# A change to a kernel

A Trainium2 kernel in raw Bass. Each change is traced through the code before it is run; then its result is given, and at the end why.

## The inputs

From the reference program:

~~~python
kernel_name = 'mk_xattn_ffn_d1_seqx_r2_0ca223'
~~~

The reference program's inputs, by name, type and shape:

~~~text
x: float32 [4, 1024, 1024]
ctx_1024: float32 [4, 1024, 512]
L0_xattn_in_proj_w: float32 [1024, 512]
L0_xattn_conv_w: float32 [1024, 4]
L0_xattn_conv_b: float32 [1024]
L0_xattn_x_proj_w: float32 [64, 1024]
L0_xattn_dt_proj_w: float32 [1024, 32]
L0_xattn_dt_proj_b: float32 [1024]
L0_xattn_A_log: float32 [1024, 16]
L0_xattn_D: float32 [1024]
L0_ffn_W_base: float32 [1024, 1024]
L0_ffn_b_base: float32 [1024]
L0_ffn_W_router: float32 [8, 1024]
L0_ffn_A_w: float32 [8, 8, 1024]
L0_ffn_B_w: float32 [8, 1024, 8]
~~~

## The kernel

This version passes the check below. Parts that the changes do not touch are left out, as marked.

~~~python
import concourse.bass as bass
from concourse import mybir
from collections import namedtuple
from contextlib import ExitStack
B, L, DM, DI, DS, DR = 4, 1024, 512, 1024, 16, 32
P = 128
NE = DI // P
NK = DM // P
NC = 4
H = 512
NEX, RANK = 8, 8
NH = NEX * RANK
NT = B * L // P
NBLK = B * NE
SCALE = 16.0 / RANK
EPS = 1e-5
HUGE = 3.4028234663852886e38
FP32, BF16 = mybir.dt.float32, mybir.dt.bfloat16
ALU = mybir.AluOpType
ACT = mybir.ActivationFunctionType
LOGEXP, SILU, SOFT = "natural_log_exp_and_others", "silu_and_others", "softplus"
LATE = 9
FIRST_SPLITS = 6
FIRST_TAIL = NBLK - LATE
RING, DECAYS, STATES, PRODS, DRIVES = 4, 4, 3, 3, 2
DIAGONALS_AT = {(NBLK - NE - 1, 12): (B - 1, 4), (NBLK - NE, 2): (B - 1, 8), (NBLK - NE, 6): (B - 1, 13)}
DECAY_AT = [(n - 2) % DS for n in range(DS)]
DECAY_AT[12] = DECAY_AT[13] = 10
FRONT = [[(0, 0), (0, 1), (1, 0)], [(1, 1), (2, 0), (2, 1)], [(3, 0), (3, 1)], [(4, 0), (4, 1), (5, 0)],
         [(5, 1), (6, 0), (6, 1)], [(7, 0), (7, 1)], [], []]
def front_halves():
    table = []
    for E in range(NBLK):
        b, r = E // NE, E % NE
        table.append([((b + 1) * NE + c, h) for c, h in FRONT[r]] if b + 1 < B else [])
    return table
HALVES = front_halves()
HALF_INDEX = {u: i for i, u in enumerate(u for row in HALVES for u in row)}
SPREAD_OUT = (((2, 3, 4, 4), (5, 6, 7, 8), (9, 10, 11, 12)), (6, 10, 14), (6, 10, 15))
IN_ONE_GO = (((5,), (8,), (12,)), (7, 10, 14), (7, 10, 15))
IN_TWOS = (((3, 3, 5, 5), (6, 6, 8, 8), (10, 10, 11, 11)), (6, 9, 13), (7, 10, 14))
def front_plan(E):
    if ON_PE[E] and len(HALVES[E]):
        return IN_TWOS
    return SPREAD_OUT if E < LATE and E % NE < NE - 1 else IN_ONE_GO
def gate_at(E):
    if E % NE == NE - 1 and E // NE + 1 < B:
        return (5, 6) if E // NE + 1 in DIAGONALS else (4, 5)
    return ((3, 4) if E < NE else (4, 5)) if ON_PE[E] else (2, 3)
def sizes_at(E):
    if E % NE == NE - 1 and E // NE + 1 < B:
        return (7, 8) if E // NE + 1 in DIAGONALS else (6, 7)
    return ((1, 2) if E < NE else (2, 3)) if ON_PE[E] else (0, 1)
COMPLETE = [[U for U, h in (HALVES[E - 1][2:] if E else []) + HALVES[E][:2] if h == 1] for E in range(NBLK)]
B_ROWS = (1, 3, 6, 8, 11, 14)
DIAGONALS = {0: (3, 5, 8, 10, 13), B - 1: (4, 8, 13)}
ON_PE = [DIAGONALS.get(E // NE, ()) if E else () for E in range(NBLK)]
POOL_ROWS = {0: (1, 6, 11, 14), B - 1: (1, 6, 11, 14)}
ON_POOL = [(1, 6, 14) if E == NE - 1 else POOL_ROWS[E // NE] if ON_PE[E] else tuple(n for n in B_ROWS if n != 8 or len(HALVES[E]) > 1) for E in range(NBLK)]
P_STEPS = [(E, n) for E in range(NBLK) for n in ON_POOL[E]]
K_STEPS = [(E, n) for E in range(NBLK) for n in ON_PE[E]]
R_STEPS = [(E, n) for E in range(NBLK) for n in range(DS) if n not in ON_POOL[E]]
D_STEPS = [s for s in R_STEPS if s not in K_STEPS]
FIRST_PIECE = 2
PIECES = [range(len(DIAGONALS[0]) * 4 * i // (DS - FIRST_PIECE), len(DIAGONALS[0]) * 4 * (i + 1) // (DS - FIRST_PIECE))
          for i in range(DS - FIRST_PIECE)]
P_INDEX = {s: i for i, s in enumerate(P_STEPS)}
K_INDEX = {s: i for i, s in enumerate(K_STEPS)}
R_INDEX = {s: i for i, s in enumerate(R_STEPS)}
D_INDEX = {s: i for i, s in enumerate(D_STEPS)}
P_BEFORE = [sum(len(ON_POOL[e]) for e in range(E)) for E in range(NBLK + 1)]
K_BEFORE = [sum(len(ON_PE[e]) for e in range(E)) for E in range(NBLK + 1)]
R_BEFORE = [DS * E - P_BEFORE[E] for E in range(NBLK + 1)]
D_BEFORE = [R_BEFORE[E] - K_BEFORE[E] for E in range(NBLK + 1)]
T_BEFORE = [sum(bool(ON_PE[e]) for e in range(E)) for E in range(NBLK + 1)]
SPREAD = tuple(n for n in range(DS) if any(s[1] == n for s in D_STEPS))
Places = namedtuple("Places", "turned routed gates masks sums xnT")
def after(engine, semaphore, count):
    if count <= 0:
        return
    engine.wait_ge(semaphore, count)
def half(h):
    return slice(h * H, (h + 1) * H)
def program(nc, t_in, out):
    u_d, yy_d = (nc.dram_tensor(name, (B, DI, L), FP32, kind="Internal").ap() for name in ("u_d", "yy_d"))
    bc_d = nc.dram_tensor("bc_d", (B, 2 * DS, L), FP32, kind="Internal").ap()
    x_rows, u_rows, yy_tiles, out_tiles = (
        dram.rearrange("b (k p) l -> (b k) p l", p=P) for dram in (t_in["x"], u_d, yy_d, out))
    with ExitStack() as stack:
        def sb(name, shape, dt=FP32):
            return stack.enter_context(nc.sbuf_tensor(name, shape, dt))
        def sem(name):
            return stack.enter_context(nc.semaphore(name))
# ... lines 94 to 98 left out
        conv = sb("conv", [P, 2, L])
# ... lines 100 to 117 left out
        w_o = sb("w_o", [P, NE, DI])
# ... lines 119 to 130 left out
        row = [stack.enter_context(nc.psum_tensor(f"row{i}", [P, L], FP32)) for i in range(2)]
        y_ps = stack.enter_context(nc.psum_tensor("y_ps", [P, L], FP32))
        bank_a = stack.enter_context(nc.psum_tensor("bank_a", [P, H], FP32))
        bank_b = stack.enter_context(nc.psum_tensor("bank_b", [P, H], FP32))
        NHX = NH + NEX
# ... lines 136 to 140 left out
        def alone_at(j):
            return alone[(j - FIRST_TAIL) % 2]
# ... lines 143 to 161 left out
        first_split = sem("first_split")
        b_turned, bT_ready, diagonal_ready, du_turned, duT_ready = (sem(n) for n in (
            "b_turned", "bT_ready", "diagonal_ready", "du_turned", "duT_ready"))
        dt_ready, v_copied, delta_ready, du_ready = (sem(n) for n in ("dt_ready", "v_copied", "delta_ready", "du_ready"))
        gsum_ready, gmean_ready, gsq_ready, glnvar_ready, grstd_ready, gbias_ready, sz_ready, gate_turned, gate_copied = (
            sem(n) for n in ("gsum_ready", "gmean_ready", "gsq_ready", "glnvar_ready", "grstd_ready", "gbias_ready",
                             "sz_ready", "gate_turned", "gate_copied"))
        a_step, skip_ready, skip_used, b_ready, pool_drive, dve_drive, decay_ready, scan_done, prod_ready, summed, yy_ready = (
            sem(n) for n in ("a_step", "skip_ready", "skip_used", "b_ready", "pool_drive", "dve_drive", "decay_ready",
                             "scan_done", "prod_ready", "summed", "yy_ready"))
        x1_tail = sem("x1_tail")
# ... lines 173 to 180 left out
        def scan_of(step):
            return step[0] * DS + step[1] + 1
        def x1_place(j):
            if j <= FIRST_TAIL:
                return x1[:, j % 2, :]
            return ctx[:, j - FIRST_TAIL - 1, :] if j <= FIRST_TAIL + NK else c_rows[:, j - FIRST_TAIL - 1 - NK, :]
        def yy_place(j):
            k = j - FIRST_TAIL - 1
            return b_rows[:, k, :] if k < len(B_ROWS) else drive_rows[:, k - len(B_ROWS), :]
        def front_bank(E, i):
            return bank_a if front_plan(E) is not IN_ONE_GO and i != 1 else bank_b
        def diagonal(b, n):
            if b == 0:
                return w_o[:, DIAGONALS[0].index(n), :]
            return (b_rows[:, 1, :], b_rows[:, 3, :], conv[:, 0, :])[DIAGONALS[b].index(n)]
        def duT(E):
            return w_o[:, len(DIAGONALS[0]), :] if E < NE else conv[:, 1, :]
        def du_bank(E, h):
            return bank_a if E < NE and h == 1 else bank_b
        def diagonals_before(b, n):
            return (DIAGONALS[b].index(n) + 1 if n is not None else 0) + (len(DIAGONALS[0]) if b else 0)
        block = stack.enter_context(nc.Block())
        @block.sync
        def _(sp):
            def load_ctx(b, k):
                if b == 1:
                    sp.wait_ge(x0_ready, NE)
                elif b > 1:
                    sp.wait_ge(us_used, (b - 1) * 2 * NE)
                sp.dma_start(ctx[:, k, :], t_in["ctx"][b, :, k, :]).then_inc(ctx_in[k], 16)
            def load_w_in(U):
                if U >= 2:
                    if U - 2 < NE:
                        sp.wait_ge(x0_ready, U - 1)
                    else:
                        sp.wait_ge(x_ready, HALF_INDEX[U - 2, 1] + 1)
                sp.dma_start(w_in[:, U % 2, :, :], t_in["w_in"][U % NE]).then_inc(w_in_in[U % 2], 16)
            def load_xrow(E):
                after(sp, gate_turned, 2 * E)
                sp.dma_start(xrow[:, :], x_rows[E]).then_inc(xrow_in, 16)
            def store_u(U):
                sp.wait_ge(u_ready, U + 1)
                sp.dma_start(u_rows[U], decay[:, U % DECAYS, :] if U < NE else conv[:, U % 2, :]).then_inc(u_out[U % 2], 16)
            def load_us(b, s):
                if s == 0:
                    for i in range(2):
                        sp.wait_ge(u_out[i], 16 * (b + 1) * (NE // 2))
                    sp.wait_ge(x_ready, HALF_INDEX[b * NE + NE - 1, 1] + 1)
                after(sp, us_used, (b - 1) * 2 * NE + s - NE + 1)
                h, c = s // NE, s % NE
                sp.dma_start(ctx[:, c // 2, half(c % 2)], u_rows[b * NE + c][:, half(h)]).then_inc(us_in[c], 16)
            def load_u_again(E):
                sp.wait_ge(u_out[E % 2], 16 * (E // 2 + 1))
                after(sp, skip_used, E)
                sp.dma_start(skip[:, :], u_rows[E]).then_inc(u_again_in, 16)
            def store_bc(b):
                sp.wait_ge(xd_copied, 2 * b + 2)
                sp.dma_start(bc_d[b], xd[0:2 * DS, :]).then_inc(bc_out, 16)
            def load_c(q):
                if q >= NBLK * DS:
                    return
                b, n = q // (NE * DS), q % DS
                sp.wait_ge(bc_out, 16 * (b + 1))
                after(sp, prod_ready, q - RING + 1)
                sp.dma_start(c_rows[:, q % RING, :], bc_d[b, DS + n:DS + n + 1, :].to_broadcast([P, L])).then_inc(c_in[q % RING], 16)
            def load_b(b, i):
                sp.wait_ge(bc_out, 16 * (b + 1))
                if (b * NE, B_ROWS[i]) not in P_INDEX:
                    return
                last = max([0] + [P_INDEX[s] + 1 for s in P_STEPS if s[0] < b * NE and s[1] == B_ROWS[i]])
                after(sp, pool_drive, last)
                sp.dma_start(b_rows[:, i, :], bc_d[b, B_ROWS[i]:B_ROWS[i] + 1, :].to_broadcast([P, L])).then_inc(b_in[i], 16)
            def store_yy(E):
                b, e = E // NE, E % NE
                sp.wait_ge(yy_ready, E + 1)
                sp.dma_start(yy_d[b, :, e * P:(e + 1) * P].rearrange("(k p) c -> p k c", p=P),
                             yy[:, :].rearrange("p (k c) -> p k c", c=P)).then_inc(yy_out, 16)
            def load_x(j):
                if j <= FIRST_TAIL:
                    after(sp, x1_ready, 16 * j)
                    for h in range(2):
                        after(sp, res_out[h], 16 * (j - 1))
                elif j <= FIRST_TAIL + NK:
                    sp.wait_ge(us_used, (B - 1) * 2 * NE)
                else:
                    sp.wait_ge(prod_ready, NBLK * DS)
                sp.dma_start(x1_place(j), x_rows[j]).then_inc(x_in if j <= FIRST_TAIL else x_tail[j - FIRST_TAIL - 1], 16)
            def load_yy(j, stored):
                sp.wait_ge(yy_out, 16 * stored)
                sp.wait_ge(scan_done, NBLK * DS)
                sp.dma_start(yy_place(j), yy_tiles[j]).then_inc(yy_tail[j - FIRST_TAIL - 1], 16)
            def store_half(j, h):
                sp.wait_ge(res_ready, 2 * j + h + 1)
                sp.dma_start(out_tiles[j][:, half(h)], x1_place(j)[:, half(h)]).then_inc(res_out[h], 16)
# ... lines 275 to 297 left out
            for i in range(1, RING - 1):
                load_c(i)
            for i in range(2, len(B_ROWS)):
                load_b(0, i)
            def section(E, m):
                b, r, j = E // NE, E % NE, E - LATE
                load_c(E * DS + m + RING - 1)
                last = r == NE - 1 and b + 1 < B
                if last:
                    if m == 4:
                        store_bc(b + 1)
                    for i, n in enumerate(B_ROWS):
                        if m == max(n + 1, 6 + i):
                            load_b(b + 1, i)
                if E == 1 and m == 0:
                    sp.dma_start(w_ra[:, :, :], t_in["w_ra"]).then_inc(dense_in, 16)
                if E == NE and m in range(DS - NE, DS):
                    if m == DS - NE:
                        sp.wait_ge(b_ready, R_INDEX[K_STEPS[K_BEFORE[NE] - 1]] + 1)
                    sp.dma_start(w_o[:, m - (DS - NE), :], t_in["w_o"][:, m - (DS - NE), :]).then_inc(dense_in, 16)
                if m == 2 and j >= 1:
                    store_half(j - 1, 1)
                if m == 3:
                    if E:
                        store_yy(E - 1)
                    if j >= -1:
                        load_x(j + 1)
                if m == (5 if gate_at(E) != (2, 3) else 4) and E + 1 < NBLK:
                    load_xrow(E + 1)
                if m == 7 and E + 1 < NBLK:
                    load_u_again(E + 1)
                for i, at in enumerate((7, 10, 14)):
                    if m == at and len(HALVES[E]) > i and HALVES[E][i][1] == 1 and HALVES[E][i][0] + 2 < NBLK:
                        load_w_in(HALVES[E][i][0] + 2)
                if m == 13:
                    for U in COMPLETE[E]:
# ... lines 334 to 366 left out
        def _(pe):
            freed = [None]
            freed_a = [None]
            def take_bank_a():
                if freed_a[0] is not None:
                    pe.wait_ge(*freed_a[0])
            def take_bank_b():
                if freed[0] is not None:
                    pe.wait_ge(*freed[0])
            def project(E, i, ks):
                U, h = HALVES[E][i]
# ... lines 378 to 393 left out
            def dt_half(E, h):
                take_bank_b()
                pe.wait_ge(xd_copied, 2 * (E // NE) + h + 1)
                nc.tensor.matmul(bank_b[:, :], w_bdt[96:96 + DR, E % NE * P:(E % NE + 1) * P], xd[96:96 + DR, half(h)],
                                 start=True, stop=True).then_inc(dt_ready, 1)
                freed[0] = v_copied, 2 * E + h - 1
            def turn_gate(E, h):
                take_bank_b()
                if h == 0:
                    pe.wait_ge(sz_ready, E + 1)
                for c in range(NE // 2):
                    last = nc.tensor.transpose(bank_b[:, c * P:(c + 1) * P], xrow[:, h * H + c * P:h * H + (c + 1) * P], ident[:, :])
                last.then_inc(gate_turned, 1)
                freed[0] = gate_copied, 2 * E + h + 1
            def reduce_u(b, h, cs):
                if 0 in cs:
                    take_bank_b()
                for c in cs:
                    pe.wait_ge(us_in[c], 16 * (2 * (b - 1) + h + 1))
                    last = nc.tensor.matmul(bank_b[:, :], w_x[:, c, :], ctx[:, c // 2, half(c % 2)], start=(c == 0), stop=(c == NE - 1))
                    last.then_inc(us_used, 1)
                if NE - 1 in cs:
                    freed[0] = xd_copied, 2 * b + h + 1
            def spread(E, n):
                q = E * DS + n
                if E == 0 and n == 0:
                    pe.wait_ge(first_split, FIRST_SPLITS)
                elif n == 0 and E % NE == 0:
                    pe.wait_ge(split_done, E // NE)
                after(pe, scan_done, q - 1)
                for h in range(2):
                    last = nc.tensor.matmul(row[n % 2][:, half(h)], sel[:, SPREAD.index(n), :], parts[:, E // NE % 2, half(h)], start=True, stop=True)
                last.then_inc(b_ready, 1)
            def turn_b(b, bank):
                if b == 0:
                    take_bank_a()
                else:
                    take_bank_b()
                pe.wait_ge(xd_copied, 2 * b + 2)
                for c in range(NE):
                    last = nc.tensor.transpose(bank[:, c * 2 * DS:(c + 1) * 2 * DS], xd[0:2 * DS, c * P:(c + 1) * P], ident[0:2 * DS, 0:2 * DS])
                last.then_inc(b_turned, 1)
                (freed_a if b == 0 else freed)[0] = bT_ready, 1 if b == 0 else 2
            def turn_du(E, h):
                bank = du_bank(E, h)
                if bank is bank_a:
                    take_bank_a()
                else:
                    take_bank_b()
                if h == 0:
                    pe.wait_ge(du_ready, E + 1)
                for c in range(NE // 2):
                    last = nc.tensor.transpose(bank[:, c * P:(c + 1) * P], du[:, E % 2, h * H + c * P:h * H + (c + 1) * P], ident[:, :])
                last.then_inc(du_turned, 1)
                (freed_a if bank is bank_a else freed)[0] = duT_ready, 2 * T_BEFORE[E] + h + 1
            def times_b(E, n):
                b, q = E // NE, E * DS + n
                pe.wait_ge(diagonal_ready, diagonals_before(b, n))
                pe.wait_ge(duT_ready, 2 * T_BEFORE[E] + 2)
                pe.wait_ge(scan_done, q - 1)
                for c in range(NE):
                    at = slice(c * P, (c + 1) * P)
                    last = nc.tensor.matmul(row[n % 2][:, at], duT(E)[:, at], diagonal(b, n)[:, at], start=True, stop=True)
                last.then_inc(b_ready, 1)
            def turn_into_y(source, first, last_one):
                for i in range(NE):
                    last = nc.tensor.matmul(y_ps[:, i * P:(i + 1) * P], source[:, i * P:(i + 1) * P], ident[:, :],
                                            start=(first and i % (H // P) == 0), stop=last_one, is_transpose=True, skip_group_check=True)
                return last
            def add_skip(E):
                pe.wait_ge(skip_ready, E + 1)
                turn_into_y(skip, False, False).then_inc(skip_used, 1)
            def add_up(q):
                E, n = q // DS, q % DS
                if n == 0:
                    after(pe, yy_ready, E)
                pe.wait_ge(prod_ready, q + 1)
                turn_into_y(prod[:, q % PRODS, :], n == 0, n == DS - 1).then_inc(summed, 1)
# ... lines 472 to 486 left out
            def route(j, at):
                pe.wait_ge(xnT_ready, 2 * j + 2)
                after(pe, hl_ready, j)
                for k in range(NE):
                    last = nc.tensor.matmul(at.routed, at.xnT[:, k, :], w_ra[:, k, :], start=(k == 0), stop=(k == NE - 1))
                last.then_inc(ra_ready, 1)
            def product(j, h, ks, at, single):
                if 0 in ks and single:
                    if h == 0:
                        pe.wait_ge(hl_ready, j + 1)
                    else:
                        pe.wait_ge(res_ready, 2 * j + 1)
                elif 0 in ks:
                    pe.wait_ge(res_ready, 2 * j if j == FIRST_TAIL else 2 * j - 1 + h)
                for k in ks:
                    nc.tensor.matmul(at.sums[h][:, :], at.xnT[:, k, :], w_o[:, k, half(h)], start=(k == 0), stop=False)
            def turn_gates(j, at, single):
                pe.wait_ge(g_ready, j + 1)
                if single:
                    take_bank_b()
                nc.tensor.transpose(at.gates, g[:, :], ident[:, :]).then_inc(g_turned, 1)
                freed[0] = gT_ready, j + 1
            def experts(j, h, at):
                pe.wait_ge(gT_ready, j + 1)
                nc.tensor.matmul(at.sums[h][:, :], gT[:, :], w_bdt[0:NH + 1, half(h)], start=False, stop=True).then_inc(o_ready, 1)
            def project_first(c):
                after(pe, first_done, c - 1)
                pe.wait_ge(w_in_in[c % 2], 16 * (c // 2 + 1))
                for k in range(NK):
                    if c == 0:
                        pe.wait_ge(ctx_in[k], 16)
                    for h in range(2):
                        last = nc.tensor.matmul(row[c % 2][:, half(h)], w_in[:, c % 2, k, :], ctx[:, k, half(h)],
                                                start=(k == 0), stop=(k == NK - 1), skip_group_check=True)
                last.then_inc(x0_ready, 1)
            def project_end():
                c = NE - 1
                pe.wait_ge(first_done, c - 1)
                pe.wait_ge(w_in_in[c % 2], 16 * (c // 2 + 1))
                for h in range(2):
                    for k in range(NK):
                        last = nc.tensor.matmul(row[c % 2][:, half(h)], w_in[:, c % 2, k, :], ctx[:, k, half(h)],
                                                start=(k == 0), stop=(k == NK - 1), skip_group_check=True)
                    last.then_inc(x0_ready if h else end_x, 1)
            def reduce_end(h):
                c = NE - 1
                if h == 0:
                    pe.wait_ge(end_u, 1)
                else:
                    pe.wait_ge(u_ready, NE)
                nc.tensor.matmul(y_ps[:, half(h)], w_x[:, c, :], decay[:, c % DECAYS, half(h)], start=False, stop=True,
                                 skip_group_check=True).then_inc(u_used if h else end_used, 1)
            def reduce_first(c):
                pe.wait_ge(u_ready, c + 1)
                for h in range(2):
                    last = nc.tensor.matmul(y_ps[:, half(h)], w_x[:, c, :], decay[:, c % DECAYS, half(h)], start=(c == 0), stop=False,
                                            skip_group_check=True)
                last.then_inc(u_used, 1)
# ... lines 545 to 564 left out
            def section(E, m):
# ... lines 566 to 591 left out
                if r == NE - 2 and b + 1 < B and 5 <= m <= 8:
                    if ON_PE[E]:
                        cs = {6: range(3), 7: range(3, 5), 8: range(5, NE)}.get(m, ())
                    else:
                        cs = range(2 * (m - 5), 2 * (m - 5) + 2)
                    reduce_u(b + 1, 0, cs)
                if dense:
                    at = (6, 8, 9, 10) if ON_PE[E] else (6, 7, 9, 10)
                    if m in at:
                        k = 2 * at.index(m)
                        product(j, 0, [k, k + 1], beside, True)
                    if m == 11:
# ... lines 604 to 606 left out
                for i, at in enumerate(front_plan(E)[0]):
                    if m in at and len(HALVES[E]) > i and m >= 9:
                        project(E, i, [k for k in range(NK) if at[k % len(at)] == m])
                if dense:
                    if m >= 13:
                        product(j, 1, range(2 * (m - 13), NE if m == 15 else 2 * (m - 13) + 2), beside, True)
                    if m == 15:
                        experts(j, 1, beside)
                if q >= 2 and m != 2:
                    if m == 3:
                        add_up(q - 3)
                    add_up(q - 2)
                if m == 6:
                    add_skip(E)
                if m == 15 and E + 1 < NBLK and ON_PE[E + 1]:
                    turn_du(E + 1, 0)
                    if E + 1 < NE:
                        turn_du(E + 1, 1)
                if m == 0 and E >= NE and ON_PE[E]:
                    turn_du(E, 1)
            for E in range(NBLK):
                for m in range(DS):
                    section(E, m)
            add_up(NBLK * DS - 2)
            add_up(NBLK * DS - 1)
            pe.wait_ge(scan_done, NBLK * DS)
            for i in range(2):
                turn(FIRST_TAIL, i, alone_at(FIRST_TAIL), False)
            route(FIRST_TAIL, alone_at(FIRST_TAIL))
            for j in range(FIRST_TAIL, NT):
                here, then, more = alone_at(j), alone_at(j + 1), j + 1 < NT
# ... lines 638 to 650 left out
        def _(act):
            def table(name):
                nc.scalar.preload_act_table_set(name)
            def gate_sum(E):
                act.wait_ge(xrow_in, 16 * (E + 1))
                after(act, gmean_ready, E)
                nc.scalar.activation(xrow[:, :], xrow[:, :], ACT.Copy, accum_out=gsum[:, :]).then_inc(gsum_ready, 1)
                act.wait_ge(gsum_ready, E + 1)
                after(act, gbias_ready, E)
                nc.scalar.activation(gmean[:, :], gsum[:, :], ACT.Copy, scale=-1.0 / DI).then_inc(gmean_ready, 1)
            def gate_squares(E):
                act.wait_ge(gmean_ready, E + 1)
                after(act, dve_drive, D_BEFORE[max(E - 1, 0)])
                after(act, pool_drive, P_BEFORE[max(E - 1, 0)])
                after(act, glnvar_ready, E)
                nc.scalar.activation(du[:, E % 2, :], xrow[:, :], ACT.Square, bias=gmean[:, :], accum_out=gsq[:, :]).then_inc(gsq_ready, 1)
            def gate_scale(E):
                act.wait_ge(gsq_ready, E + 1)
                after(act, grstd_ready, E)
                nc.scalar.activation(glnvar[:, :], gsq[:, :], ACT.Ln, bias=eps[:, :], scale=1.0 / DI).then_inc(glnvar_ready, 1)
                act.wait_ge(glnvar_ready, E + 1)
                after(act, sz_ready, E)
                nc.scalar.activation(grstd[:, :], glnvar[:, :], ACT.Exp, scale=-0.5).then_inc(grstd_ready, 1)
                act.wait_ge(grstd_ready, E + 1)
                nc.scalar.activation(gbias[:, :], gmean[:, :], ACT.Copy, scale=grstd[:, :]).then_inc(gbias_ready, 1)
            def gate_rows(E):
                act.wait_ge(gbias_ready, E + 1)
                nc.scalar.activation(xrow[:, :], xrow[:, :], ACT.Silu, bias=gbias[:, :], scale=grstd[:, :]).then_inc(sz_ready, 1)
            def take_gate(E, h):
                act.wait_ge(gate_turned, 2 * E + h + 1)
                after(act, yy_ready, E)
                nc.scalar.activation(gate[:, half(h)], bank_b[:, :], ACT.Copy).then_inc(gate_copied, 1)
            def take_v(E, h):
                act.wait_ge(dt_ready, 2 * E + h + 1)
                after(act, du_ready, E - 1)
                nc.scalar.activation(delta[:, E % 2, half(h)], bank_b[:, :], ACT.Identity,
                                     bias=ch[:, E % NE, NC + 1:NC + 2]).then_inc(v_copied, 1)
            def soften(E):
                if E:
                    act.wait_ge(v_copied, 2 * E)
                    nc.scalar.activation(delta[:, E % 2, :], delta[:, E % 2, :], ACT.Softplus).then_inc(delta_ready, 1)
                else:
                    for h in range(2):
                        act.wait_ge(dt_ready, h + 1)
                        last = nc.scalar.activation(delta[:, 0, half(h)], row[0][:, half(h)], ACT.Softplus, bias=ch[:, 0, NC + 1:NC + 2])
                    last.then_inc(delta_ready, 1)
# ... lines 697 to 715 left out
            def finish_u(U):
                if U >= NE:
                    act.wait_ge(conv_done, HALF_INDEX[U, 1] + 1)
                    u = conv[:, U % 2, :]
                else:
                    act.wait_ge(first_done, U + 1)
                    u = decay[:, U % DECAYS, :]
                nc.scalar.activation(u, u, ACT.Silu).then_inc(u_ready, 1)
            def take_xd(b, h):
# ... lines 725 to 729 left out
                else:
# ... lines 731 to 733 left out
                    after(act, split_rest2, b - 1)
                source = y_ps[:, half(h)] if b == 0 else bank_b[:, :]
                nc.scalar.activation(xd[:, half(h)], source, ACT.Copy).then_inc(xd_copied, 1)
            def split_first(b):
                act.wait_ge(xd_copied, 2 * b + 2)
                after(act, b_ready, R_BEFORE[(b - 1) * NE])
                nc.scalar.activation(parts[:, b % 2, :], xd[0:96, :], ACT.Copy).then_inc(split_high, 1)
            def split_second(b):
                act.wait_ge(split_rest, b)
                for p in (32, 64):
                    last = nc.scalar.activation(parts[p:p + 32, b % 2, :], xd[p:p + 32, :], ACT.Copy)
                last.then_inc(split_mid, 1)
            def split_third(b):
                act.wait_ge(split_rest2, b)
                nc.scalar.activation(parts[64:96, b % 2, :], xd[64:96, :], ACT.Copy).then_inc(split_done, 1)
            def take_bT(b, bank):
                act.wait_ge(b_turned, 1 if b == 0 else 2)
                if b:
                    act.wait_ge(diagonal_ready, len(DIAGONALS[0]))
                nc.scalar.activation(bT[:, :, :], bank[:, 0:NE * 2 * DS], ACT.Copy).then_inc(bT_ready, 1)
            def make_diagonal(b, n, cs):
                act.wait_ge(bT_ready, 1 if b == 0 else 2)
                if b and 0 in cs:
                    act.wait_ge(u_out[0], 16 * NBLK // 2)
                    act.wait_ge(pool_drive, P_BEFORE[b * NE])
                for c in cs:
                    last = nc.scalar.activation(diagonal(b, n)[:, c * P:(c + 1) * P], ident[:, :], ACT.Copy, scale=bT[:, c, n:n + 1])
                if NE - 1 in cs:
                    last.then_inc(diagonal_ready, 1)
            def take_du(E, h):
                act.wait_ge(du_turned, 2 * T_BEFORE[E] + h + 1)
                if T_BEFORE[E]:
                    act.wait_ge(b_ready, R_INDEX[K_STEPS[K_BEFORE[E] - 1]] + 1)
                if E == (B - 1) * NE:
                    act.wait_ge(u_out[1], 16 * NBLK // 2)
                nc.scalar.activation(duT(E)[:, half(h)], du_bank(E, h)[:, :], ACT.Copy).then_inc(duT_ready, 1)
            def make_decay(E, n):
                q = E * DS + n
                if n == 0:
                    act.wait_ge(delta_ready, E + 1)
                if (E, n) in P_INDEX:
                    after(act, scan_done, q - 1)
                    to = row[n % 2]
                else:
                    i = R_INDEX[E, n]
                    if i >= DECAYS:
                        act.wait_ge(scan_done, scan_of(R_STEPS[i - DECAYS]))
# ... lines 781 to 784 left out
            def scale_skip(E):
                act.wait_ge(du_ready, E + 1)
                nc.scalar.activation(skip[:, :], skip[:, :], ACT.Copy, scale=a[:, E % NE, DS:DS + 1]).then_inc(skip_ready, 1)
            def row_sum(j):
                if j <= FIRST_TAIL:
                    act.wait_ge(x1_ready, 16 * (j + 1))
                else:
                    act.wait_ge(x1_tail, 2 * (j - FIRST_TAIL))
                after(act, xn_turned, 2 * j)
                after(act, nmean_ready, j)
                nc.scalar.activation(xn[:, :], x1_place(j), ACT.Copy, accum_out=rowsum[:, :]).then_inc(rowsum_ready, 1)
                act.wait_ge(rowsum_ready, j + 1)
                after(act, xn_ready, j)
                nc.scalar.activation(nmean[:, :], rowsum[:, :], ACT.Copy, scale=-1.0 / DI).then_inc(nmean_ready, 1)
            def squares(j):
                act.wait_ge(nmean_ready, j + 1)
                nc.scalar.activation(xn[:, :], x1_place(j), ACT.Square, bias=nmean[:, :], accum_out=sumsq[:, :]).then_inc(sumsq_ready, 1)
            def inverse_std(j):
                act.wait_ge(sumsq_ready, j + 1)
                nc.scalar.activation(lnvar[:, :], sumsq[:, :], ACT.Ln, bias=eps[:, :], scale=1.0 / DI).then_inc(lnvar_ready, 1)
                act.wait_ge(lnvar_ready, j + 1)
                nc.scalar.activation(rstd[:, :], lnvar[:, :], ACT.Exp, scale=-0.5).then_inc(rstd_ready, 1)
                act.wait_ge(rstd_ready, j + 1)
                nc.scalar.activation(nbias[:, :], nmean[:, :], ACT.Copy, scale=rstd[:, :]).then_inc(nbias_ready, 1)
            def normalise(j):
                act.wait_ge(nbias_ready, j + 1)
                nc.scalar.activation(xn[:, :], x1_place(j), ACT.Identity, bias=nbias[:, :], scale=rstd[:, :]).then_inc(xn_ready, 1)
            def take_turned(j, i, at, single):
                act.wait_ge(xn_turned, 2 * j + i + 1)
                if not single:
                    act.wait_ge(o_ready, 2 * j if j == FIRST_TAIL else 2 * j - 2)
                k = (NE // 2) * i
                nc.scalar.activation(at.xnT[:, k:k + NE // 2, :], at.turned[i][:, :], ACT.Copy).then_inc(xnT_ready, 1)
            def take_routing(j, at):
                act.wait_ge(ra_ready, j + 1)
                after(act, g_ready, j)
                nc.scalar.activation(hl[:, 0:NHX], at.routed, ACT.Copy).then_inc(hl_ready, 1)
            def exp_gap(j):
                act.wait_ge(top_ready, j + 1)
                after(act, mask_ready, j)
                nc.scalar.activation(egap[:, :], top[:, 0:1], ACT.Exp, bias=top[:, 1:2], scale=-1.0).then_inc(egap_ready, 1)
                act.wait_ge(egap_ready, j + 1)
                after(act, gate1_ready, j)
                nc.scalar.activation(esum[:, :], egap[:, :], ACT.Identity, bias=unit[:, :], scale=1.0 / SCALE).then_inc(esum_ready, 1)
            def take_gates(j, at):
                act.wait_ge(g_turned, j + 1)
                nc.scalar.activation(gT[:, :], at.gates, ACT.Copy).then_inc(gT_ready, 1)
            def begin_first(c):
                act.wait_ge(x0_ready, c + 1)
                if c >= DECAYS:
                    act.wait_ge(u_used, c - DECAYS + 1)
                    act.wait_ge(u_out[c % 2], 16 * ((c - DECAYS) // 2 + 1))
                nc.scalar.activation(decay[:, c % DECAYS, :], row[c % 2][:, :], ACT.Identity, bias=ch[:, c, NC:NC + 1],
                                     scale=ch[:, c, NC - 1:NC]).then_inc(first_begun, 1)
            def begin_end(h):
                c = NE - 1
                if h == 0:
                    act.wait_ge(end_x, 1)
                    act.wait_ge(u_used, c - DECAYS + 1)
                    act.wait_ge(u_out[c % 2], 16 * ((c - DECAYS) // 2 + 1))
                else:
                    act.wait_ge(x0_ready, NE)
                nc.scalar.activation(decay[:, c % DECAYS, half(h)], row[c % 2][:, half(h)], ACT.Identity, bias=ch[:, c, NC:NC + 1],
                                     scale=ch[:, c, NC - 1:NC]).then_inc(end_begun, 1)
            def finish_end(h):
                act.wait_ge(end_done, h + 1)
                u = decay[:, (NE - 1) % DECAYS, half(h)]
                nc.scalar.activation(u, u, ACT.Silu).then_inc(u_ready if h else end_u, 1)
# ... lines 853 to 881 left out
            def section(E, m):
                b, r, j = E // NE, E % NE, E - LATE
                dense = j >= 0
                for i, at in enumerate(front_plan(E)[1]):
                    if m == at and len(HALVES[E]) > i:
                        begin_conv(E, i)
                if (E, m + 1) in P_INDEX:
                    make_decay(E, m + 1)
                for n in range(DS):
                    step = (E if n >= 2 else E + 1, n)
                    if DECAY_AT[n] == m and step in R_INDEX:
                        make_decay(*step)
                if m == 0:
                    scale_skip(E)
                if m == 0 and ON_PE[E]:
                    take_du(E, 0)
                if m == (0 if E < NE else 1) and ON_PE[E]:
                    take_du(E, 1)
                if dense and m == 7:
                    exp_gap(j)
                last = r == NE - 1 and b + 1 < B
                if not last and m - 1 in sizes_at(E) and E + 1 < NBLK:
                    take_v(E + 1, sizes_at(E).index(m - 1))
                if last and m == 4:
                    take_xd(b + 1, 1)
                    split_first(b + 1)
                if last and b + 1 in DIAGONALS and m == 5:
                    take_bT(b + 1, bank_b)
                if E == 0 and m == 1:
                    take_bT(0, bank_a)
                if dense and m in (3, 4):
                    take_turned(j, m - 3, beside, True)
                if m - 1 in gate_at(E):
                    take_gate(E, gate_at(E).index(m - 1))
                if last and m - 1 in sizes_at(E):
                    take_v(E + 1, sizes_at(E).index(m - 1))
                if last and m == 7:
                    split_second(b + 1)
# ... lines 920 to 979 left out
        def _(dve):
# ... lines 981 to 984 left out
            def taps_first(c):
                dve.wait_ge(first_begun, c + 1)
                for back in range(1, NC):
                    if back > 1:
                        dve.wait_ge(first_step, c * (NC - 2) + back - 1)
                    nc.vector.scalar_tensor_tensor(decay[:, c % DECAYS, back:], row[c % 2][:, 0:L - back], ch[:, c, NC - 1 - back:NC - back],
                                                   decay[:, c % DECAYS, back:], ALU.mult, ALU.add).then_inc(first_step if back < NC - 1 else first_done, 1)
            def taps_end(h):
                c = NE - 1
                dve.wait_ge(end_begun, h + 1)
                for back in range(1, NC):
                    if back > 1:
                        dve.wait_ge(end_step, h * (NC - 2) + back - 1)
                    first = H if h else back
                    to = decay[:, c % DECAYS, first:half(h).stop]
                    nc.vector.scalar_tensor_tensor(to, row[c % 2][:, first - back:half(h).stop - back], ch[:, c, NC - 1 - back:NC - back],
                                                   to, ALU.mult, ALU.add).then_inc(end_step if back < NC - 1 else end_done, 1)
            def taps(E, i):
                U, h = HALVES[E][i]
                c, k, bank = U % NE, HALF_INDEX[U, h], front_bank(E, i)
                dve.wait_ge(conv_begun, k + 1)
                for back in range(1, NC):
                    if back > 1:
                        dve.wait_ge(conv_step, k * (NC - 2) + back - 1)
                    end = min(h * H + H + back, L)
                    to = conv[:, U % 2, h * H + back:end]
                    nc.vector.scalar_tensor_tensor(to, bank[:, 0:end - h * H - back], ch[:, c, NC - 1 - back:NC - back],
                                                   to, ALU.mult, ALU.add).then_inc(conv_step if back < NC - 1 else conv_done, 1)
            def drive(E, n):
                if n == 0:
                    dve.wait_ge(du_ready, E + 1)
                dve.wait_ge(b_ready, R_INDEX[E, n] + 1)
                nc.vector.tensor_tensor(row[n % 2][:, :], du[:, E % 2, :], row[n % 2][:, :], ALU.mult).then_inc(dve_drive, 1)
            def scan(E, n):
# ... lines 1019 to 1023 left out
                else:
                    i = R_INDEX[E, n]
                    if (E, n) in K_INDEX:
                        dve.wait_ge(b_ready, i + 1)
                    else:
                        dve.wait_ge(dve_drive, D_INDEX[E, n] + 1)
# ... lines 1030 to 1033 left out
            def gated_y(E):
                dve.wait_ge(summed, E * DS + DS)
                dve.wait_ge(gate_copied, 2 * E + 2)
                after(dve, yy_out, E * 16)
                nc.vector.tensor_tensor(yy[:, :], gate[:, :], y_ps[:, :], ALU.mult).then_inc(yy_ready, 1)
            def largest(j):
                dve.wait_ge(hl_ready, j + 1)
                after(dve, egap_ready, j)
                nc.vector.memset(pause[:, :], 0.0)
                nc.vector.max(top[:, :], hl[:, NH:NHX]).then_inc(top_ready, 1)
                dve.wait_ge(top_ready, j + 1)
                nc.vector.memset(top[:, 2:], -HUGE).then_inc(rest_masked, 1)
                dve.wait_ge(consts_set, 4)
                dve.wait_ge(rest_masked, j + 1)
                nc.vector.match_replace(left[:, :], top[:, :], hl[:, NH:], HUGE).then_inc(left_ready, 1)
            def first_gate(j):
                dve.wait_ge(esum_ready, j + 1)
                nc.vector.reciprocal(gate1[:, :], esum[:, :]).then_inc(gate1_ready, 1)
# ... lines 1052 to 1066 left out
            def add_residual(j, h, at):
                dve.wait_ge(o_ready, 2 * j + h + 1)
                x = x1_place(j)[:, half(h)]
                nc.vector.tensor_tensor(x, x, at.sums[h][:, :], ALU.add).then_inc(res_ready, 1)
# ... lines 1071 to 1087 left out
            def section(E, m):
# ... lines 1089 to 1101 left out
                if dense and m == 10:
                    if r == NE - 2 and b + 1 < B:
                        dve.wait_ge(xd_copied, 2 * (b + 1) + 1)
                    elif len(HALVES[E]) > 1:
                        dve.wait_ge(conv_done, HALF_INDEX[HALVES[E][1]] + 1)
                    elif r == NE - 1 and b + 1 < B:
                        dve.wait_ge(v_copied, 2 * (E + 1))
# ... lines 1109 to 1121 left out
            def choose(j):
                largest(j)
                first_gate(j)
                gates(j, alone_at(j))
# ... lines 1126 to 1132 left out
        def _(pool):
            def make_du(E):
                pool.wait_ge(delta_ready, E + 1)
                pool.wait_ge(u_again_in, 16 * (E + 1))
                after(pool, dve_drive, D_BEFORE[max(E - 1, 0)])
                after(pool, du_turned, 2 * T_BEFORE[max(E - 1, 0)])
                nc.gpsimd.tensor_tensor(du[:, E % 2, :], delta[:, E % 2, :], skip[:, :], ALU.mult).then_inc(du_ready, 1)
            def drive(E, n):
                i, k = P_INDEX[E, n], B_ROWS.index(n)
                if n == B_ROWS[0]:
                    pool.wait_ge(du_ready, E + 1)
                pool.wait_ge(b_in[k], 16 * (E // NE + 1))
                if i >= DRIVES:
                    pool.wait_ge(scan_done, scan_of(P_STEPS[i - DRIVES]))
                nc.gpsimd.tensor_tensor(drive_rows[:, i % DRIVES, :], du[:, E % 2, :], b_rows[:, k, :], ALU.mult).then_inc(pool_drive, 1)
            def product(q):
                pool.wait_ge(c_in[q % RING], 16 * (q // RING + 1))
                pool.wait_ge(scan_done, q + 1)
                after(pool, summed, q - PRODS + 1)
                nc.gpsimd.tensor_tensor(prod[:, q % PRODS, :], state[:, q % STATES, :], c_rows[:, q % RING, :], ALU.mult).then_inc(prod_ready, 1)
            def add_x(j, h):
                if h == 0:
                    pool.wait_ge(x_tail[j - FIRST_TAIL - 1], 16)
                    pool.wait_ge(yy_tail[j - FIRST_TAIL - 1], 16)
                x = x1_place(j)[:, half(h)]
                nc.gpsimd.tensor_tensor(x, x, yy_place(j)[:, half(h)], ALU.add).then_inc(x1_tail, 1)
            def add_yy(j, stored):
                pool.wait_ge(x_in, 16 * (j + 1))
                pool.wait_ge(yy_out, 16 * stored)
                nc.gpsimd.dma_start(x1_place(j), yy_tiles[j], accum_op=ALU.add).then_inc(x1_ready, 16)
            def split_rest_of(b, first):
                if first:
                    pool.wait_ge(split_high, b)
                    pool.wait_ge(bc_out, 16 * (b + 1))
                    if b in DIAGONALS:
                        pool.wait_ge(b_turned, 2)
                else:
                    pool.wait_ge(split_mid, b)
                nc.gpsimd.tensor_tensor(xd[0:96, :], xd[0:96, :], parts[:, b % 2, :], ALU.subtract).then_inc(split_rest if first else split_rest2, 1)
            make_du(0)
            drive(0, B_ROWS[0])
            def section(E, m):
                b, r, j = E // NE, E % NE, E - LATE
                step = (E + (m + 2) // DS, (m + 2) % DS)
                if step in P_INDEX:
                    drive(*step)
                product(E * DS + m)
                if j >= -1 and m == 6:
                    add_yy(j + 1, E if r == 0 else E - 1)
                if r == NE - 1 and b + 1 < B and m in (6, 8):
                    split_rest_of(b + 1, m == 6)
                if m == 12 and E + 1 < NBLK:
                    make_du(E + 1)
            for E in range(NBLK):
                for m in range(DS):
                    section(E, m)
            for j in range(FIRST_TAIL + 1, NT):
                for h in range(2):
                    add_x(j, h)
def kernel(**inputs):
# ... lines 1193 to 1197 left out
    bc = w_x[DR:]
    pick = np.zeros((96, len(SPREAD), P), np.float32)
    for k, n in enumerate(SPREAD):
        pick[n::32, k, :] = 1.0
    def by_partition(columns):
        return columns.reshape(NE, P, -1).transpose(1, 0, 2)
# ... lines 1204 to 1223 left out
    for name, a in arrays.items():
        arrays[name] = a = np.ascontiguousarray(a)
        t[name] = nc.dram_tensor(f"in_{name}", a.shape, mybir.dt.from_np(a.dtype), kind="ExternalInput").ap()
    out = nc.dram_tensor("out", (B, L, DI), FP32, kind="ExternalOutput").ap()
# ... lines 1228 to 1231 left out
~~~

## The check

Each version is built for the chip and then run in the instruction-level simulator with its race detector on. The run must end, and the outputs must be finite and agree with the reference within bounds. A version can fail by a data race, a semaphore race, a deadlock, NaN or inf, wrong values, a read of memory that it has not written, or a refusal by the build. The simulator fills memory that was never written with NaN and refuses most reads of bytes that still belong to an earlier tile.

## Change 1, to the kernel above

~~~diff
--- before.py
+++ after.py
@@ -23,7 +23,8 @@
 FIRST_SPLITS = 6
 FIRST_TAIL = NBLK - LATE
 RING, DECAYS, STATES, PRODS, DRIVES = 4, 4, 3, 3, 2
-DIAGONALS_AT = {(NBLK - NE - 1, 12): (B - 1, 4), (NBLK - NE, 2): (B - 1, 8), (NBLK - NE, 6): (B - 1, 13)}
+DIAGONALS_AT = {(NE - 1, 12): (1, 3), (NE - 1, 14): (1, 5), (NE, 3): (1, 8),
+                (NBLK - NE - 1, 12): (B - 1, 4), (NBLK - NE, 2): (B - 1, 8), (NBLK - NE, 6): (B - 1, 13)}
 DECAY_AT = [(n - 2) % DS for n in range(DS)]
 DECAY_AT[12] = DECAY_AT[13] = 10
 FRONT = [[(0, 0), (0, 1), (1, 0)], [(1, 1), (2, 0), (2, 1)], [(3, 0), (3, 1)], [(4, 0), (4, 1), (5, 0)],
@@ -46,17 +47,18 @@
 def gate_at(E):
     if E % NE == NE - 1 and E // NE + 1 < B:
         return (5, 6) if E // NE + 1 in DIAGONALS else (4, 5)
-    return ((3, 4) if E < NE else (4, 5)) if ON_PE[E] else (2, 3)
+    return ((3, 4) if E <= NE else (4, 5)) if ON_PE[E] else (2, 3)
 def sizes_at(E):
     if E % NE == NE - 1 and E // NE + 1 < B:
         return (7, 8) if E // NE + 1 in DIAGONALS else (6, 7)
-    return ((1, 2) if E < NE else (2, 3)) if ON_PE[E] else (0, 1)
+    return ((1, 2) if E <= NE else (2, 3)) if ON_PE[E] else (0, 1)
 COMPLETE = [[U for U, h in (HALVES[E - 1][2:] if E else []) + HALVES[E][:2] if h == 1] for E in range(NBLK)]
 B_ROWS = (1, 3, 6, 8, 11, 14)
-DIAGONALS = {0: (3, 5, 8, 10, 13), B - 1: (4, 8, 13)}
-ON_PE = [DIAGONALS.get(E // NE, ()) if E else () for E in range(NBLK)]
-POOL_ROWS = {0: (1, 6, 11, 14), B - 1: (1, 6, 11, 14)}
-ON_POOL = [(1, 6, 14) if E == NE - 1 else POOL_ROWS[E // NE] if ON_PE[E] else tuple(n for n in B_ROWS if n != 8 or len(HALVES[E]) > 1) for E in range(NBLK)]
+DIAGONALS = {0: (3, 5, 8, 10, 13), 1: (3, 5, 8), B - 1: (4, 8, 13)}
+FEWER = {**{E: () for E in range(NE + 1, 2 * NE)}, 0: (), NE - 2: (3, 5, 13), NE - 1: (5, 8, 10, 13)}
+ON_PE = [FEWER.get(E, DIAGONALS.get(E // NE, ())) for E in range(NBLK)]
+POOL_ROWS = {0: (1, 6, 11, 14), 1: (1, 6, 11, 14), B - 1: (1, 6, 11, 14)}
+ON_POOL = [(1, 14) if E == NE - 1 else (1, 6, 14) if E == NE - 2 else POOL_ROWS[E // NE] if ON_PE[E] else tuple(n for n in B_ROWS if n != 8 or len(HALVES[E]) > 1) for E in range(NBLK)]
 P_STEPS = [(E, n) for E in range(NBLK) for n in ON_POOL[E]]
 K_STEPS = [(E, n) for E in range(NBLK) for n in ON_PE[E]]
 R_STEPS = [(E, n) for E in range(NBLK) for n in range(DS) if n not in ON_POOL[E]]
@@ -190,15 +192,17 @@
         def front_bank(E, i):
             return bank_a if front_plan(E) is not IN_ONE_GO and i != 1 else bank_b
         def diagonal(b, n):
-            if b == 0:
-                return w_o[:, DIAGONALS[0].index(n), :]
+            if b < B - 1:
+                return w_o[:, DIAGONALS[b].index(n), :]
             return (b_rows[:, 1, :], b_rows[:, 3, :], conv[:, 0, :])[DIAGONALS[b].index(n)]
         def duT(E):
-            return w_o[:, len(DIAGONALS[0]), :] if E < NE else conv[:, 1, :]
+            return w_o[:, len(DIAGONALS[0]), :] if E <= NE else conv[:, 1, :]
         def du_bank(E, h):
-            return bank_a if E < NE and h == 1 else bank_b
+            return bank_a if E <= NE and h == 1 else bank_b
         def diagonals_before(b, n):
-            return (DIAGONALS[b].index(n) + 1 if n is not None else 0) + (len(DIAGONALS[0]) if b else 0)
+            return DIAGONALS[b].index(n) + 1 + sum(len(DIAGONALS[e]) for e in DIAGONALS if e < b)
+        def batches_turned(b):
+            return sum(e <= b for e in DIAGONALS)
         block = stack.enter_context(nc.Block())
         @block.sync
         def _(sp):
@@ -313,7 +317,7 @@
                     sp.dma_start(w_ra[:, :, :], t_in["w_ra"]).then_inc(dense_in, 16)
                 if E == NE and m in range(DS - NE, DS):
                     if m == DS - NE:
-                        sp.wait_ge(b_ready, R_INDEX[K_STEPS[K_BEFORE[NE] - 1]] + 1)
+                        sp.wait_ge(b_ready, R_INDEX[K_STEPS[K_BEFORE[NE + 1] - 1]] + 1)
                     sp.dma_start(w_o[:, m - (DS - NE), :], t_in["w_o"][:, m - (DS - NE), :]).then_inc(dense_in, 16)
                 if m == 2 and j >= 1:
                     store_half(j - 1, 1)
@@ -433,7 +437,7 @@
                 for c in range(NE):
                     last = nc.tensor.transpose(bank[:, c * 2 * DS:(c + 1) * 2 * DS], xd[0:2 * DS, c * P:(c + 1) * P], ident[0:2 * DS, 0:2 * DS])
                 last.then_inc(b_turned, 1)
-                (freed_a if b == 0 else freed)[0] = bT_ready, 1 if b == 0 else 2
+                (freed_a if b == 0 else freed)[0] = bT_ready, batches_turned(b)
             def turn_du(E, h):
                 bank = du_bank(E, h)
                 if bank is bank_a:
@@ -620,9 +624,9 @@
                     add_skip(E)
                 if m == 15 and E + 1 < NBLK and ON_PE[E + 1]:
                     turn_du(E + 1, 0)
-                    if E + 1 < NE:
+                    if E + 1 <= NE:
                         turn_du(E + 1, 1)
-                if m == 0 and E >= NE and ON_PE[E]:
+                if m == 0 and E > NE and ON_PE[E]:
                     turn_du(E, 1)
             for E in range(NBLK):
                 for m in range(DS):
@@ -747,13 +751,15 @@
                 act.wait_ge(split_rest2, b)
                 nc.scalar.activation(parts[64:96, b % 2, :], xd[64:96, :], ACT.Copy).then_inc(split_done, 1)
             def take_bT(b, bank):
-                act.wait_ge(b_turned, 1 if b == 0 else 2)
+                act.wait_ge(b_turned, batches_turned(b))
                 if b:
-                    act.wait_ge(diagonal_ready, len(DIAGONALS[0]))
+                    act.wait_ge(diagonal_ready, diagonals_before(b, DIAGONALS[b][0]) - 1)
                 nc.scalar.activation(bT[:, :, :], bank[:, 0:NE * 2 * DS], ACT.Copy).then_inc(bT_ready, 1)
             def make_diagonal(b, n, cs):
-                act.wait_ge(bT_ready, 1 if b == 0 else 2)
-                if b and 0 in cs:
+                act.wait_ge(bT_ready, batches_turned(b))
+                if b == 1 and 0 in cs:
+                    act.wait_ge(b_ready, R_INDEX[NE - 1, 8] + 1)
+                if b == B - 1 and 0 in cs:
                     act.wait_ge(u_out[0], 16 * NBLK // 2)
                     act.wait_ge(pool_drive, P_BEFORE[b * NE])
                 for c in cs:
@@ -895,7 +901,7 @@
                     scale_skip(E)
                 if m == 0 and ON_PE[E]:
                     take_du(E, 0)
-                if m == (0 if E < NE else 1) and ON_PE[E]:
+                if m == (0 if E <= NE else 1) and ON_PE[E]:
                     take_du(E, 1)
                 if dense and m == 7:
                     exp_gap(j)
@@ -1165,7 +1171,7 @@
                     pool.wait_ge(split_high, b)
                     pool.wait_ge(bc_out, 16 * (b + 1))
                     if b in DIAGONALS:
-                        pool.wait_ge(b_turned, 2)
+                        pool.wait_ge(b_turned, batches_turned(b))
                 else:
                     pool.wait_ge(split_mid, b)
                 nc.gpsimd.tensor_tensor(xd[0:96, :], xd[0:96, :], parts[:, b % 2, :], ALU.subtract).then_inc(split_rest if first else split_rest2, 1)
~~~

### Trace

1. Hunks in order.
 - DIAGONALS_AT gains (7,12):(1,3), (7,14):(1,5), (8,3):(1,8). These are times for ACT to write batch 1 diagonals.
 - gate_at and sizes_at use `E <= NE`, so E=8 takes batch 0's slots.
 - DIAGONALS gains 1:(3,5,8). FEWER empties ON_PE for E=9..15 and E=0, and gives E=6 (3,5,13) and E=7 (5,8,10,13). POOL_ROWS gains 1. ON_POOL[7]=(1,14), ON_POOL[6]=(1,6,14). All step indices move.
 - diagonal, duT, du_bank: batch 1 uses w_o slots 0..2, duT(8) is w_o slot 5, and half 1 of E=8 goes through bank_a. diagonals_before sums earlier batches, and batches_turned is new.
 - SP: the w_o load at E=8 waits b_ready for the last step of K_BEFORE[9].
 - turn_b, take_bT, split_rest_of: counts become batches_turned(b).
 - PE turn_du and ACT take_du: `<= NE` for E=8.
 - make_diagonal: b=1 waits b_ready for (7,8); b=3 keeps its old waits.

2. Derived tables. FEWER has no key 8, so ON_PE[8]=(3,5,8) and ON_POOL[8]=POOL_ROWS[1]=(1,6,11,14). For E=9, FEWER gives (), which is falsy, so ON_POOL[9] comes from B_ROWS. HALVES[9] is batch 1, r=1, with three halves, so 8 stays: ON_POOL[9]=(1,3,6,8,11,14). Batch 1 therefore has differing Pool rows within one batch, and the same happens in batch 0 at E=1. In batch 0 the first block E=0 has all six rows; in batch 1 the first block has four and a later one has six.

3. Diagonal counts. batches_turned(0), (1), (3) are 1, 2, 3. diagonals_before(1,3)=1+5=6, (1,5) gives 7, (1,8) gives 8, (3,4) gives 9. take_bT(1) waits diagonal_ready at 5 and take_bT(3) at 8, so bT is not overwritten before the earlier batch's diagonals are complete. times_b(8,8) waits for 8, and the third ACT diagonal, started at (8,3), supplies it. The counts agree.

4. Can ACT overwrite w_o slots 0..2 while batch 0 still reads them? Slot 0 (n=3) is last read at (6,3), slot 1 (n=5) at (7,5), slot 2 (n=8) at (7,8). make_diagonal waits `R_INDEX[NE - 1, 8] + 1`; (7,8) is not in ON_POOL[7], so the key exists. PE increments b_ready on the matmuls themselves, and the Trainium skill's TensorE page states that matmuls complete in program order, so the wait covers all three reads. Closed.

5. duT slot 5 at E=8: take_du(8) has T_BEFORE[8]=7 and waits b_ready for K_STEPS[K_BEFORE[8]-1]=(7,13), the last reader of duT(7). du_turned and duT_ready at 15 and 16 follow from 2*7+h+1. PE issues both turns at (7,15), in bank_b and bank_a; `freed_a` becomes duT_ready 16. HALVES[7] is empty, so no front half uses bank_a in E=7, and E=8's first use comes later under IN_TWOS at m=3. The printed lines order this; project itself is partly left out.

6. The w_o load at E=8, m=8 waits for K_STEPS[K_BEFORE[9]-1]=(8,8). That PE step followed all batch 1 diagonal writes by diagonal_ready 8, and duT(8) as well. PE's (8,8) does not need any SP work after m=8, since c rows run ahead by RING-1=3. No cycle here.

7. SPREAD: n=6 was on Pool or elsewhere in every block before; at E=7 it is now a DVE step, so SPREAD goes from 13 to 14 entries and `pick` follows by len(SPREAD). sel's declaration is left out and the SBUF total cannot be formed; growth is one 128-wide row per partition.

8. Which loads feed the Pool rows in batch 1? Section (7,m) runs `if m == max(n + 1, 6 + i): load_b(b + 1, i)` with b+1=1. In load_b: `if (b * NE, B_ROWS[i]) not in P_INDEX: return`. This tests only the first block, E=8.
 - i=0, n=1: (8,1) is in P_INDEX, the DMA runs and b_in[0] reaches 32.
 - i=1, n=3: (8,3) is in ON_PE[8], not in ON_POOL[8], so the call returns without a DMA. b_in[1] stays at its batch 0 value, 16.
 - i=2, n=6: loaded.
 - i=3, n=8: (8,8) is absent; it returns, and b_in[3] stays at 16.
 - i=4 and 5: loaded.

9. Does anyone wait on those? Pool's section (9,1) computes step (9,3), which is in P_INDEX by step 2, and calls drive(9,3): k=1, `pool.wait_ge(b_in[k], 16 * (E // NE + 1))` = 32. b_in[1] is 16. Before the change ON_PE[8] was empty and HALVES[8] has three halves, so ON_POOL[8] held all six rows and both loads ran.

10. Can a later load raise b_in[1] to 32? The next printed call is load_b(2,1) at E=15. (16,3) is in P_INDEX, but it waits `pool_drive` for the last (15,3) drive, which lies behind the blocked drive(9,3) on Pool's own stream. SP also cannot reach E=15: load_c waits prod_ready, and Pool's product(9*16+1) follows the blocked drive. SP lines 334 to 366 are left out and unchanged; the printed batch loads go through load_b, whose guard blocks this pair.

11. Consequences: with Pool stopped, prod_ready stays at 145, so PE's add_up, SP's load_c and then the scans and DVE stop too. Nothing supplies the missing 16. This holds on every schedule, because the missing increment is a build-time return, not a timing matter.

12. Does anything fail earlier? E=7's new gate and size slots (5,6) and (7,8) match those of E=23, which already precedes a batch with diagonals; the PE lines 566 to 591 for these are left out. split_rest_of(1) waits b_turned 2, supplied by turn_b(1). No earlier race was found on the printed lines.

13. Weighing: the certain fault is Pool's wait for b_in[1] >= 32 at drive(9,3), since load_b(1,1) returns early. A space refusal through the larger sel is possible but unsupported. The forecast is a hang in block 9.

Verdict before the run: it deadlocks (chance of passing: 3 in 100).

### Result

The version deadlocked.

~~~text
DeadlockException: Deadlock detected!
simulate(): machine quiescent with 36 timeline(s) still parked — deadlock:
  core 0 I-12625: parked on SemWait { wait: SyncWait { sync_type: semaphore, id: 205, ant_name: Some("scan_done"), wait_mode: sem_ge_imm, wait_value: Some(149), wait_reg: None }, receive_overhead_ns: 8 }
  core 0 I-16531: parked on SemWait { wait: SyncWait { sync_type: semaphore, id: 202, ant_name: Some("pool_drive"), wait_mode: sem_ge_imm, wait_value: Some(37), wait_reg: None }, receive_overhead_ns: 11 }
  core 0 I-20264: parked on SemWait { wait: SyncWait { sync_type: semaphore, id: 126, ant_name: Some("b_in1"), wait_mode: sem_ge_imm, wait_value: Some(32), wait_reg: None }, receive_overhead_ns: 8 }
[cut]
~~~

## Trying a fix

Step 8 of the trace found it: `b_in1` at 32 is `drive(9, 3)` on Pool, and `pool_drive` at 37 is that drive's own count, P_INDEX 36 plus one. The guard in `load_b` must ask about any block of the batch, which mends row 8 too.

~~~diff
--- before.py
+++ after.py
@@ -250,5 +250,5 @@
             def load_b(b, i):
                 sp.wait_ge(bc_out, 16 * (b + 1))
-                if (b * NE, B_ROWS[i]) not in P_INDEX:
+                if not any(s[0] // NE == b and s[1] == B_ROWS[i] for s in P_STEPS):
                     return
                 last = max([0] + [P_INDEX[s] + 1 for s in P_STEPS if s[0] < b * NE and s[1] == B_ROWS[i]])
~~~

Rows 3 and 8 of batch 1 are loaded in block 7, after their last batch 0 drives at E=0, so b_in[1] and b_in[3] reach 32 and later 48. Batch 3 still skips both, which keeps its diagonals in those b_rows places. No space is added. The remaining risk is a race or wrong value after block 9 that the deadlock hid; the printed counts of the later batches agree. Chance of passing: 88 in 100.

The patched version passed the check.

The run confirms the cure: both missing loads are now issued, and no second fault shows behind the deadlock; the patched version was not run on a chip. The patch gives up nothing of the change and adds only two DMAs that block 9's drives need. Rows 3 and 8 share the edited guard, so no run tested either alone. Taking those rows off Pool in blocks 9 to 15 would end only block 9's wait: `drive(16, 3)` would still ask `b_in[1]` for 48, with one load of row 3 missing.

## Why change 1 failed

The rule is the code's: a `wait_ge` whose semaphore is short of the count and has no remaining increment never passes. A chip would hang too (not run); the Trainium skill's hang page names unsatisfiable semaphore waits as a cause. Before the change block 8 kept all six rows on Pool, so a guard that looked at it alone spoke for its whole batch.

The trace in hindsight. The forecast was right, by the real cause. Steps 8, 9 and 10 decided it, and they hold. Recounted: `prod_ready` 145, T_BEFORE[8] = 7, the diagonal counts 5 and 8, and SPREAD from 13 to 14 all hold. One remark is too wide: step 1 says that all step indices move, but blocks 0 to 5 keep their rows, so indices move only from block 6 on. Step 1 also says that batch 3 keeps its old waits in `make_diagonal`; that holds for the `u_out` and `pool_drive` lines, but its `bT_ready` count goes from 2 to 3. The verdict rests on neither remark.

The result settles step 13's doubt about space: the version built and ran. The pass of the patched version, which keeps the lines of steps 3 to 6, does not contradict those steps. Steps 5, 7, 10 and 12 touched left-out lines and said so for `project`, `sel`, SP lines 334 to 366 and the PE section.

To carry over. When a change gives blocks of one batch different row tables, check every guard that samples only the batch's first block, and count each semaphore's increments against the waits of the later blocks.
